# A change to a kernel

A Trainium2 kernel in Tile for eight cores. Each change is traced through the code before it is run; then its result is given, and at the end why.

## The inputs

From the reference program:

~~~python
kernel_name = 'mk_macaron_d1_jaxref_r8_44e826'
~~~

The reference program's inputs, by name, type and shape, before any split over the cores:

~~~text
L0_attn_x: bfloat16 [1, 2048, 128]
L0_attn_Wq: bfloat16 [128, 128]
L0_attn_bq: bfloat16 [128]
L0_attn_Wk: bfloat16 [128, 128]
L0_attn_bk: bfloat16 [128]
L0_attn_Wv: bfloat16 [128, 128]
L0_attn_bv: bfloat16 [128]
L0_attn_Wo: bfloat16 [128, 128]
L0_attn_bo: bfloat16 [128]
L0_ffn_ln1_w: bfloat16 [128]
L0_ffn_ln2_w: bfloat16 [128]
L0_ffn_wq: bfloat16 [128, 128]
L0_ffn_wk: bfloat16 [128, 64]
L0_ffn_wv: bfloat16 [128, 64]
L0_ffn_wo: bfloat16 [128, 128]
L0_ffn_router_w: bfloat16 [128, 8]
L0_ffn_w_gate: bfloat16 [8, 128, 448]
L0_ffn_w_up: bfloat16 [8, 128, 448]
L0_ffn_w_down: bfloat16 [8, 448, 128]
~~~

## The kernel

This version passes the check below.

~~~python
import numpy as np
import concourse.bass as bass
from concourse import mybir
F32 = mybir.dt.float32
BF16 = mybir.dt.bfloat16
F32R = mybir.dt.float32r
F16 = mybir.dt.float16
U32 = mybir.dt.uint32
ACT = mybir.ActivationFunctionType
ALU = mybir.AluOpType
GROUPS = [list(range(8))]
SHIFT = -30.0
def input_shard_spec():
    return {}
def _tables():
    tok = (np.arange(256)[None, :] * 8 + np.arange(8)[:, None]).astype(np.float32)
    d = np.arange(128) % 4
    inv = (np.float32(1.0) / np.float32(10000.0) ** (np.arange(0, 8, 2, dtype=np.float32) / np.float32(8))).astype(np.float32)
    inv2 = np.power(np.float32(10000.0), np.float32(-2.0) * np.arange(4, dtype=np.float32) / np.float32(8)).astype(np.float32)
    ang = tok[:, None, :] * inv[d][None, :, None]
    ang2 = tok[:, None, :] * inv2[d][None, :, None]
    fac = np.cos(ang2) + np.sin(ang2)
    r = np.arange(128) // 16
    jj = np.arange(128) % 16
    key = 8 * jj + r
    qry = 8 * np.arange(16)[None, :] + np.arange(8)[:, None]
    neg = np.where(key[None, None, :] <= qry[:, :, None], 0.0, -1.0e30)
    neg = np.tile(np.concatenate([neg, np.zeros_like(neg)], axis=1), (1, 4, 1))
    return np.concatenate([np.cos(ang), np.sin(ang), fac, neg], axis=2).astype(np.float32).reshape(1024, -1)
def _shared():
    p = np.arange(128)
    c = (p % 32) // 8
    ident = np.eye(128, dtype=np.float32)
    nmq = np.where(c == 2, -1.0, 0.0)[:, None]
    nmk = np.where(c == 1, -1.0, 0.0)[:, None]
    m2 = (c[:, None] == np.arange(4)[None, :]).astype(np.float32)
    iota = np.tile(np.arange(8, dtype=np.float32)[None, :], (128, 1))
    half = np.full((128, 2), -0.5)
    i16 = (p[:, None] % 32 == np.arange(32)[None, :] % 16).astype(np.float32)
    return np.concatenate([ident, nmq, nmk, m2, iota, half, i16, np.ones((128, 64))], axis=1).astype(np.float32)
def kernel(tc, ins, outs):
    K(tc, ins, outs).build()
class K:
    def __init__(self, tc, ins, outs):
        self.tc, self.nc, self.ins, self.out = tc, tc.nc, ins, outs[0]
    def build(self):
        tc = self.tc
        with (
            tc.sbuf_pool(name="cst", bufs=1) as self.cst,
            tc.sbuf_pool(name="wrk", bufs=2) as self.wrk,
            tc.psum_pool(name="pss", bufs=2) as self.pss,
            tc.psum_pool(name="pso", bufs=1) as self.pso,
            tc.psum_pool(name="psm", bufs=3) as self.psm,
        ):
            self.setup()
            bufs = [t[:] for t in self.kr.values()] + [t[:, 0:t.shape[1] - 32] for t in self.vt.values()] + [t[:] for t in self.ob]
            self.nsem = 0
            with tc.collective(replica_groups=GROUPS, shared_outs=bufs, sems=len(bufs)) as self.cc:
                with tc.manual_schedule():
                    self.main()
    def setup(self):
        nc, cst, ins = self.nc, self.cst, self.ins
        pid = nc.sync.partition_id()
        tab = nc.inline_tensor(_tables(), name="own_tab")
        shr = nc.inline_tensor(_shared(), name="own_shr")
        xv = ins["L0_attn_x"][0].rearrange("(x j r) d -> x j r d", r=8, j=128)
        self.xb = []
        for c in range(2):
            t = cst.tile([128, 1, 128], BF16, name=f"xb{c}")
            nc.sync.dma_start(out=t[:], in_=xv[c, :, bass.ds(pid, 1), :])
            self.xb.append(t)
        self.tabs = cst.tile([128, 896], F32, name="tabs")
        nc.sync.dma_start(out=self.tabs[:], in_=tab[bass.ds(pid * 128, 128), :])
        self.shrd = cst.tile([128, 240], F32, name="shrd")
        nc.scalar.dma_start(out=self.shrd[:], in_=shr[:, :])
        s = self.shrd
        self.idf = s[:, 0:128]
        self.nmq, self.nmk = s[:, 128:129], s[:, 129:130]
        self.m2 = s[:, 130:134]
        self.iota = s[:, 134:142]
        self.half = s[:, 142:144]
        self.idb = cst.tile([128, 128], BF16, name="idb")
        nc.vector.tensor_copy(self.idb[:], self.idf)
        self.i16 = cst.tile([128, 2, 16], BF16, name="i16")
        nc.vector.tensor_copy(self.i16[:].rearrange("p a b -> p (a b)"), s[:, 144:176])
        self.negm = cst.tile([128, 128], BF16, name="negm")
        def load(name, shape, view, eng=nc.scalar, dt=BF16):
            t = cst.tile(shape, dt, name="w_" + name)
            eng.dma_start(out=t[:], in_=view)
            return t
        g = ins
        wk = load("wk", [128, 64], g["L0_ffn_wk"][:, :])
        wq = load("wq", [128, 128], g["L0_ffn_wq"][:, :])
        self.wv = load("wv", [128, 64], g["L0_ffn_wv"][:, :])
        ln = cst.tile([128, 2], BF16, name="lnw_b")
        nc.scalar.dma_start(out=ln[:, 0:1], in_=g["L0_ffn_ln1_w"].rearrange("(p o) -> p o", o=1))
        nc.scalar.dma_start(out=ln[:, 1:2], in_=g["L0_ffn_ln2_w"].rearrange("(p o) -> p o", o=1))
        self.lnw = cst.tile([128, 2], F32, name="lnw")
        nc.vector.tensor_copy(self.lnw[:], ln[:])
        self.WK = cst.tile([128, 2, 2, 128], BF16, name="WK")
        self.WQ = cst.tile([128, 4, 2, 128], BF16, name="WQ")
        nc.vector.memset(self.WK[:], 0.0)
        nc.vector.memset(self.WQ[:], 0.0)
        def arrange(copy, neg, dst, src):
            n = dst.shape[1]
            for k in range(n):
                def bc(a, w):
                    return a.unsqueeze(2).broadcast_to((128, 4, 3, w))
                v0 = dst[:, k, 0, :].rearrange("p (i c d) -> p i c d", i=4, c=4)
                v1 = dst[:, k, 1, :].rearrange("p (i c d) -> p i c d", i=4, c=4)
                copy(v0[:, :, 0:3, :], bc(src[k], 8))
                neg(v1[:, :, 0:3, 0:4], bc(src[k][:, :, 4:8], 4))
                copy(v1[:, :, 0:3, 4:8], bc(src[k][:, :, 0:4], 4))
        self.load_late()
        kv = wk[:].rearrange("p (r i d) -> p r i d", r=2, i=4)
        qv = wq[:].rearrange("p (r i a d) -> p r a i d", r=2, i=4, a=2)
        arrange(nc.vector.tensor_copy, lambda o, i: nc.vector.tensor_scalar_mul(o, i, -1.0), self.WK[:], [kv[:, r] for r in range(2)])
        arrange(nc.scalar.copy, lambda o, i: nc.scalar.mul(o, i, -1.0), self.WQ[:], [qv[:, r, a] for r in range(2) for a in range(2)])
        self.ones = cst.tile([1, 128], BF16, name="ones")
        nc.vector.memset(self.ones[:], 1.0)
        self.zer = cst.tile([128, 512], BF16, name="zer")
        nc.vector.memset(self.zer[:], 0.0)
        self.shift = cst.tile([128, 1], F32, name="shift")
        nc.vector.memset(self.shift[:], SHIFT)
        self.kt, self.vt, self.kr = {}, {}, {}
        for L in range(3):
            for c in range(2):
                nk = 1 if L == 1 else 2
                hv = 16 if L == 1 else 8
                dt = (F32, F16, F32R)[L]
                self.kt[L, c] = cst.tile([128, nk * 8, 8, 16], F16, name=f"kt{L}{c}")
                self.kr[L, c] = cst.tile([128, 8, nk * 128], F16, name=f"kr{L}{c}")
                w = 8 * hv * 9
                self.vt[L, c] = cst.tile([128, w + 32], dt, name=f"vt{L}{c}")
                nc.gpsimd.memset(self.vt[L, c][:, w:w + 32].bitcast(F32) if L == 2 else self.vt[L, c][:, w:w + 32], 0.0)
        self.ob = [cst.tile([128, 8, 128], BF16, name=f"ob{c}") for c in range(2)]
    def load_late(self):
        nc, cst, g = self.nc, self.cst, self.ins
        def load(name, shape, view):
            t = cst.tile(shape, BF16, name="w_" + name)
            nc.sync.dma_start(out=t[:], in_=view)
            return t
        self.wo = load("wo", [128, 128], g["L0_ffn_wo"][:, :])
        self.rw = load("rw", [128, 8], g["L0_ffn_router_w"][:, :])
        self.wg = cst.tile([128, 8, 448], BF16, name="wg")
        self.wu = cst.tile([128, 8, 448], BF16, name="wu")
        self.wd = cst.tile([112, 8, 4, 128], BF16, name="wd")
        for h in range(2):
            e = slice(4 * h, 4 * h + 4)
            nc.sync.dma_start(out=self.wg[:, e, :], in_=g["L0_ffn_w_gate"][e].rearrange("e d m -> d e m"))
            nc.sync.dma_start(out=self.wu[:, e, :], in_=g["L0_ffn_w_up"][e].rearrange("e d m -> d e m"))
            nc.sync.dma_start(out=self.wd[:, e], in_=g["L0_ffn_w_down"][e].rearrange("e (m p) d -> p e m d", p=112))
        self.mats = [load(n, [128, 128], g["L0_attn_" + n][:, :]) for n in ("Wq", "Wk", "Wv", "Wo")]
        self.brow = cst.tile([1, 128], BF16, name="brow")
        nc.sync.dma_start(out=self.brow[:], in_=g["L0_attn_bo"].rearrange("(o p) -> o p", o=1))
        self.bcolb = cst.tile([128, 3], BF16, name="bcol_b")
        nc.sync.dma_start(out=self.bcolb[:, 2:3], in_=g["L0_attn_bv"].rearrange("(p o) -> p o", o=1))
        nc.sync.dma_start(out=self.bcolb[:, 0:1], in_=g["L0_attn_bq"].rearrange("(p o) -> p o", o=1))
        nc.sync.dma_start(out=self.bcolb[:, 1:2], in_=g["L0_attn_bk"].rearrange("(p o) -> p o", o=1))
    def prep_mid(self):
        nc, cst = self.nc, self.cst
        self.bcol = cst.tile([128, 2], F32, name="bcol")
        nc.gpsimd.tensor_copy(self.bcol[:], self.bcolb[:, 0:2])
        ps = self.psm.tile([128, 4, 128], BF16, name="mt", tag="m")
        for k in range(4):
            nc.tensor.transpose(ps[:, k, :], self.mats[k][:], self.idb[:])
        wt = cst.tile([128, 4, 128], BF16, name="wt")
        nc.vector.tensor_copy(wt[:], ps[:])
        self.T = {n: wt[:, k, :] for k, n in enumerate(("Wq", "Wk", "Wv", "Wo"))}
        pb = self.psm.tile([1, 128], F32, name="bps", tag="m")
        nc.tensor.matmul(pb[:], self.bcolb[:, 2:3], self.T["Wo"], start=True, stop=False)
        nc.tensor.matmul(pb[:], self.ones[:, 0:1], self.brow[:], start=False, stop=True)
        self.bo2 = cst.tile([1, 2, 128], F16, name="bo2")
        nc.vector.tensor_copy(self.bo2[:, 0, :], pb[:])
        nc.vector.tensor_tensor(self.bo2[:, 1, :], pb[:], self.bo2[:, 0, :], op=ALU.subtract)
    def gather(self, out, src, pat):
        sem = self.cc.sems[self.nsem]
        self.nsem += 1
        inc = self.cc.remote_dma_broadcast_einops(out, src, remote_sem=sem, repeat=pat)
        self.cc.wait_inc(sem, inc, acquire=[out])
    def reorder(self, L, c, copy):
        copy(
            self.kt[L, c][:].rearrange("p q r j -> p r q j"),
            self.kr[L, c][:].rearrange("p r (q j) -> p r q j", j=16),
        )
    def ln_scales(self, x):
        nc, w = self.nc, self.wrk
        st = w.tile([128, 6], F32, name="bst")
        nc.vector.bn_stats(st[:], x)
        mv = w.tile([128, 2], F32, name="bmv")
        nc.vector.bn_aggr(mv[:], st[:])
        ve = w.tile([128, 2], F32, name="bve")
        nc.vector.tensor_scalar(ve[:, 0:1], mv[:, 1:2], 1e-5, None, ALU.add)
        nc.vector.tensor_scalar(ve[:, 1:2], mv[:, 1:2], 1.0 + 1e-6, 1e-11, ALU.mult, ALU.add)
        sc = w.tile([128, 2], F32, name="bsc")
        nc.gpsimd.tensor_tensor(sc[:], ve[:], self.half, op=ALU.pow)
        return mv, sc
    def split_T(self, h, wcol, tagp):
        nc, w = self.nc, self.wrk
        ps = self.psm.tile([128, 128], F32, name="tps", tag="m")
        nc.tensor.transpose(ps[:], h, self.idf)
        t = w.tile([128, 2, 128], F16, name="hT_" + tagp)
        if wcol is None:
            nc.vector.tensor_copy(t[:, 0, :], ps[:])
            nc.vector.tensor_tensor(t[:, 1, :], ps[:], t[:, 0, :], op=ALU.subtract)
        else:
            nc.vector.tensor_scalar(t[:, 0, :], ps[:], wcol, None, ALU.mult)
            nc.vector.scalar_tensor_tensor(t[:, 1, :], ps[:], wcol, t[:, 0, :], ALU.mult, ALU.subtract)
        return t
    def pre_ffn(self, L, c, x, order):
        nc, w = self.nc, self.wrk
        mv, sc = self.ln_scales(x)
        yield
        h = w.tile([128, 128], F32, name="h")
        nc.vector.tensor_scalar(h[:], x, mv[:, 0:1], sc[:, 1:2], ALU.subtract, ALU.mult)
        yield
        hT = self.split_T(h[:], self.lnw[:, 0:1], "q")
        yield
        cs = self.tabs[:, c * 128:c * 128 + 128]
        sn = self.tabs[:, 256 + c * 128:256 + c * 128 + 128]
        def rope(W, ks, nm, out):
            n = len(ks)
            t = []
            for rot in range(2):
                ps = self.psm.tile([128, n, 128], F32, name="rps", tag="m")
                for i, k in enumerate(ks):
                    for s in range(2):
                        nc.tensor.matmul(ps[:, i, :], W[:, k, rot, :], hT[:, s, :], start=s == 0, stop=s == 1)
                tt = w.tile([128, n, 128], F32, name=f"rt{rot}_{n}")
                tb = (cs if rot == 0 else sn).unsqueeze(1).broadcast_to((128, n, 128))
                nc.vector.tensor_tensor(tt[:], ps[:], tb, op=ALU.mult)
                t.append(tt)
            yield
            nc.vector.tensor_tensor(t[0][:], t[0][:], t[1][:], op=ALU.add)
            hi = w.tile([128, n, 128], F16, name=f"rhi{n}")
            (nc.scalar.copy if L == 0 and c == 0 else nc.vector.tensor_copy)(hi[:], t[0][:])
            nc.vector.scalar_tensor_tensor(out, hi[:], nm, t[0][:], ALU.mult, ALU.add)
            yield
        for what in order:
            if what == "k":
                kk = w.tile([128, 2, 128], F16, name="kloc")
                yield from rope(self.WK, (0, 1), self.nmk, kk[:])
                self.gather(self.kr[L, c][:], kk[:].rearrange("p n j -> p (n j)"), "R p f -> S p R f")
            elif what == "v":
                psv = self.psm.tile([16, 8, 64], F32, name="vps", tag="m")
                for b in range(8):
                    for s in range(2):
                        nc.tensor.matmul(psv[:, b, :], hT[:, s, b * 16:b * 16 + 16], self.wv[:], start=s == 0, stop=s == 1)
                yield
                vl = w.tile([16, 8 * 8, 9], F32R if L == 2 else F32, name=f"vloc{L}")
                nc.vector.tensor_copy(vl[:, :, 8:9], self.shrd[0:16, 176:240].unsqueeze(2))
                (nc.scalar.copy if L == 0 else nc.vector.tensor_copy)(vl[:, :, 0:8], psv[:].rearrange("p b (h d) -> p (b h) d", d=8))
                self.gather(self.vt[L, c][:, 0:576], vl[:].rearrange("p a b -> p (a b)"), "R p f -> S (R p) f")
                yield
            else:
                q = w.tile([128, 4, 128], F16, name=f"qloc{c}")
                for hf in range(2):
                    yield from rope(self.WQ, (2 * hf, 2 * hf + 1), self.nmq, q[:, 2 * hf:2 * hf + 2, :])
                self.q[L, c] = q
        xl = w.tile([128, 128], F32, name=f"xl{c}")
        nc.vector.tensor_scalar(xl[:], x, mv[:, 0:1], sc[:, 0:1], ALU.subtract, ALU.mult)
        self.res[L, c] = xl[:]
        yield
    def pre_mha(self, L, c, x):
        nc, w = self.nc, self.wrk
        mv, sc = self.ln_scales(x)
        yield
        h = w.tile([128, 128], F32, name="h")
        nc.vector.tensor_scalar(h[:], x, mv[:, 0:1], sc[:, 0:1], ALU.subtract, ALU.mult)
        yield
        ps = self.psm.tile([128, 128], F32, name="tps", tag="m")
        nc.tensor.transpose(ps[:], h[:], self.idf)
        hT = w.tile([128, 128], F16, name="hT_m")
        nc.vector.tensor_copy(hT[:], ps[:])
        yield
        fac = self.tabs[:, 512 + c * 128:512 + c * 128 + 128]
        psq = self.psm.tile([128, 2, 128], F32, name="qps", tag="m")
        nc.tensor.matmul(psq[:, 0, :], self.T["Wk"], hT[:], start=True, stop=True)
        nc.tensor.matmul(psq[:, 1, :], self.T["Wq"], hT[:], start=True, stop=True)
        kk = w.tile([128, 128], F16, name="kloc2")
        nc.vector.scalar_tensor_tensor(kk[:], psq[:, 0, :], self.bcol[:, 1:2], fac, ALU.add, ALU.mult)
        self.gather(self.kr[L, c][:], kk[:], "R p f -> S p R f")
        qf = w.tile([128, 128], F16, name="qf")
        nc.vector.scalar_tensor_tensor(qf[:], psq[:, 1, :], self.bcol[:, 0:1], fac, ALU.add, ALU.mult)
        q = w.tile([128, 4, 128], F16, name=f"qloc{c}")
        for g in range(4):
            nc.vector.tensor_scalar(q[:, g, :], qf[:], self.m2[:, g:g + 1], None, ALU.mult)
        self.q[L, c] = q
        yield
        vl = w.tile([16, 8 * 16, 9], F16, name="vloc2")
        nc.gpsimd.memset(vl[:, :, 8:9], 1.0)
        for hb in range(2):
            psv = self.psm.tile([16, 4, 128], F32, name="vps", tag="m")
            for b in range(4):
                bb = hb * 4 + b
                nc.tensor.matmul(psv[:, b, :], hT[:, bb * 16:bb * 16 + 16], self.T["Wv"], start=True, stop=True)
            nc.vector.tensor_copy(vl[:, hb * 64:hb * 64 + 64, 0:8], psv[:].rearrange("p b (h d) -> p (b h) d", d=8))
            yield
        self.gather(self.vt[L, c][:, 0:1152], vl[:].rearrange("p a b -> p (a b)"), "R p f -> S (R p) f")
        self.res[L, c] = x
        yield
    def attn(self, L, c):
        nc, w = self.nc, self.wrk
        mid = L == 1
        pdt = (F32, BF16, F32R)[L]
        na = 1 if mid else 2
        q = self.q[L, c]
        if (L, c) not in self.o:
            self.zero(L, c)
        o = self.o[L, c]
        if mid:
            own, other = [range(0, 4), range(4, 8)], [range(0, 4), range(4, 8)]
        else:
            own, other = [range(0, 2), range(2, 4), range(4, 8)], [range(k, k + 2) for k in range(0, 8, 2)]
        scale = float(1.0 / np.sqrt(np.float32(8)))
        order = []
        if c == 1:
            order += [([(0, b) for b in f], g) for f in other for g in range(0, 4, na)]
        order += [([(c, b) for b in f], g) for f in own for g in range(0, 4, na)]
        steps = []
        for f, g in order:
            segs, off = [], 0
            for (kc, b) in f:
                q0 = 16 * b if kc == c else 0
                segs.append((kc, b, q0, off, 128 - q0, kc == c))
                off += na * (128 - q0)
            steps.append((g, segs, off))
        seen = set()
        def need(kc):
            if kc not in seen:
                seen.add(kc)
                if (L, kc) not in self.ordered:
                    self.ordered.add((L, kc))
                    self.reorder(L, kc, nc.vector.tensor_copy)
        def cols(t, n):
            if na == 1:
                return t.unsqueeze(1)
            return t.rearrange("p (a n) -> p a n", a=na)
        def segs_small(st):
            return st[1][0][5]
        def scores(st, pr):
            g, segs, tot = st
            need(segs[0][0])
            s = self.pss.tile([128, 2, 512], F32, name="s", tag="s")
            for (kc, b, q0, off, n, dg) in segs:
                for hd in range(2):
                    i = 2 * pr + hd
                    kl = self.kt[L, kc][32 * i:32 * i + 32, b if mid else 8 * (g // 2) + b].rearrange("p r j -> p (r j)")
                    nc.tensor.matmul(cols(s[:, hd, off:off + na * n], n), kl, q[32 * i:32 * i + 32, g:g + na, q0:128], start=True, stop=not dg)
                if dg:
                    for hd in range(2):
                        i = 2 * pr + hd
                        nc.tensor.matmul(
                            cols(s[:, hd, off:off + na * n], n)[:, :, 0:16], self.negm[32 * i:32 * i + 16, :],
                            self.i16[32 * i:32 * i + 16, 0:na, :], start=False, stop=True,
                        )
            p = w.tile([128, 2, 512], pdt, name=f"p{L}", tag="pm" if mid else "p", bufs=6)
            nc.scalar.activation(p[:, :, 0:tot], s[:, :, 0:tot], ACT.Exp, scale=scale, bias=self.shift[:])
            return p
        def back(st, pp, half):
            g, segs, tot = st
            m = (len(segs) + 1) // 2
            for (kc, b, q0, off, n, dg) in segs[m * half:m * half + m]:
                for i in range(4):
                    hidx = 4 * i + g if mid else (g // 2) * 4 + i
                    nh = 16 if mid else 8
                    c0 = (b * nh + hidx) * 9
                    nc.tensor.matmul(
                        o[32 * i:32 * i + 32, g:g + na, q0:128], self.vt[L, kc][:, c0:c0 + 32],
                        cols(pp[i // 2][:, i % 2, off:off + na * n], n), start=False, stop=False, skip_group_check=True,
                    )
        last = None
        for st in steps:
            pp = []
            for pr in range(2):
                pp.append(scores(st, pr))
                if last is not None:
                    back(*last, pr)
                tot = st[2]
                self.cols += tot * (4 if L == 0 or (L == 2 and segs_small(st)) else 1) // 2 + tot // 4
                self.warm(o, self.fill[L, c] - self.cols)
                self.cols = 0
                yield
            last = (st, pp)
        back(*last, 0)
        back(*last, 1)
    def zero(self, L, c):
        o = self.pso.tile([128, 4, 128], F32, name="o", tag="o")
        self.o[L, c] = o
        self.nc.tensor.matmul(o[:].rearrange("p a b -> p (a b)"), self.zer[0:1, 0:128], self.zer[0:1, :], start=True, stop=False, skip_group_check=True)
    def warm(self, o, n):
        while n > 0:
            k = min(n, 512)
            n -= k
            self.nc.tensor.matmul(
                o[:].rearrange("p a b -> p (a b)")[:, 0:k], self.zer[:, 0:128], self.zer[:, 0:k],
                start=False, stop=False, skip_group_check=True,
            )
    def post(self, L, c):
        nc, w = self.nc, self.wrk
        o, xres = self.o[L, c], self.res[L, c]
        mid = L == 1
        ot = w.tile([128, 4, 128], F32, name="ot")
        nc.vector.tensor_copy(ot[:], o[:])
        yield
        ps = self.psm.tile([128, 4, 4, 32], F32, name="ops", tag="m")
        for g in range(4):
            nc.tensor.transpose(ps[:, g].rearrange("p a b -> p (a b)"), ot[:, g, :], self.idf)
        rc = w.tile([128, 16], F32, name="rc")
        pv = ps[:].rearrange("p g i d -> p (g i) d")
        nc.vector.reciprocal(rc[:], pv[:, :, 8])
        ao = w.tile([128, 128], F32, name="ao")
        rv = rc[:].rearrange("p (g i) -> p g i", i=4).unsqueeze(3).broadcast_to((128, 4, 4, 8))
        if mid:
            nc.vector.tensor_tensor(ao[:].rearrange("p (i g d) -> p g i d", i=4, g=4), ps[:, :, :, 0:8], rv, op=ALU.mult)
        else:
            av = ao[:].rearrange("p (r i a d) -> p r a i d", r=2, i=4, a=2)
            for r in range(2):
                gs = slice(2 * r, 2 * r + 2)
                nc.vector.tensor_tensor(av[:, r], ps[:, gs, :, 0:8], rv[:, gs], op=ALU.mult)
        yield
        aT = self.split_T(ao[:], None, "o")
        yield
        px = self.psm.tile([128, 128], F32, name="xps", tag="m")
        wo = self.T["Wo"] if mid else self.wo[:]
        if mid:
            nc.tensor.matmul(px[:], self.ones[:], self.bo2[:, 0, :], start=True, stop=False)
            nc.tensor.matmul(px[:], self.ones[:], self.bo2[:, 1, :], start=False, stop=False)
        nc.tensor.matmul(px[:], aT[:, 0, :], wo, start=not mid, stop=False)
        nc.tensor.matmul(px[:], aT[:, 1, :], wo, start=False, stop=True)
        x1 = w.tile([128, 128], F32, name=f"x1_{c}")
        nc.vector.tensor_tensor(x1[:], px[:], xres, op=ALU.add)
        self.x1[c] = x1
        if mid:
            self.xs[c] = x1
        yield
    def moe(self, L, c):
        nc, w = self.nc, self.wrk
        x, x1 = self.xs[c], self.x1[c]
        st = w.tile([128, 6], F32, name="bst")
        nc.vector.bn_stats(st[:], x1[:])
        mv = w.tile([128, 2], F32, name="bmv")
        nc.vector.bn_aggr(mv[:], st[:])
        ms = w.tile([128, 1], F32, name="ms")
        nc.vector.tensor_scalar(ms[:], mv[:, 0:1], mv[:, 0:1], 1e-6, ALU.mult, ALU.add)
        nc.vector.tensor_tensor(ms[:], ms[:], mv[:, 1:2], op=ALU.add)
        rr = w.tile([128, 1], F32, name="rr")
        nc.gpsimd.tensor_tensor(rr[:], ms[:], self.half[:, 0:1], op=ALU.pow)
        yield
        hf = w.tile([128, 128], F32, name="hf")
        nc.vector.tensor_scalar(hf[:], x1[:], rr[:], None, ALU.mult)
        yield
        hT = self.split_T(hf[:], self.lnw[:, 1:2], "m")
        yield
        pl = self.psm.tile([128, 8], F32, name="lps", tag="m")
        nc.tensor.matmul(pl[:], hT[:, 0, :], self.rw[:], start=True, stop=False)
        nc.tensor.matmul(pl[:], hT[:, 1, :], self.rw[:], start=False, stop=True)
        lg = w.tile([128, 8], F32, name="lg")
        nc.vector.tensor_copy(lg[:], pl[:])
        acc = w.tile([128, 128], F32, name=f"acc{c}")
        we = w.tile([128, 8], F32, name="we")
        def route():
            ma = w.tile([128, 8], F32, name="ma")
            mb = w.tile([128, 8], F32, name="mb")
            ia = w.tile([128, 8], U32, name="ia")
            ib = w.tile([128, 8], U32, name="ib")
            nc.vector.max(ma[:], lg[:])
            nc.vector.max_index(ia[:], ma[:], lg[:])
            fi = w.tile([128, 2], F32, name="fi")
            nc.vector.tensor_copy(fi[:, 0:1], ia[:, 0:1])
            l2 = w.tile([128, 8], F32, name="l2")
            nc.vector.tensor_scalar(l2[:], self.iota, fi[:, 0:1], -3.0e38, ALU.is_equal, ALU.mult)
            nc.vector.tensor_tensor(l2[:], l2[:], lg[:], op=ALU.add)
            nc.vector.max(mb[:], l2[:])
            nc.vector.max_index(ib[:], mb[:], l2[:])
            nc.vector.tensor_copy(fi[:, 1:2], ib[:, 0:1])
            df = w.tile([128, 1], F32, name="df")
            nc.vector.tensor_tensor(df[:], mb[:, 0:1], ma[:, 0:1], op=ALU.subtract)
            e2 = w.tile([128, 1], F32, name="e2")
            nc.scalar.activation(e2[:], df[:], ACT.Exp)
            yield
            den = w.tile([128, 1], F32, name="den")
            nc.vector.tensor_scalar(den[:], e2[:], 4.0, 4.0, ALU.mult, ALU.add)
            wt2 = w.tile([128, 2], F32, name="wt2")
            nc.vector.reciprocal(wt2[:, 0:1], den[:])
            nc.vector.tensor_tensor(wt2[:, 1:2], wt2[:, 0:1], e2[:], op=ALU.mult)
            wb = w.tile([128, 8], F32, name="wb")
            nc.vector.tensor_scalar(we[:], self.iota, fi[:, 0:1], wt2[:, 0:1], ALU.is_equal, ALU.mult)
            nc.vector.tensor_scalar(wb[:], self.iota, fi[:, 1:2], wt2[:, 1:2], ALU.is_equal, ALU.mult)
            nc.vector.tensor_tensor(we[:], we[:], wb[:], op=ALU.add)
            nc.vector.scalar_tensor_tensor(acc[:], x1[:], 0.5, x[:], ALU.mult, ALU.add)
            yield
        ns = 2 if L == 0 else 1
        def down(e, a2s):
            py = self.psm.tile([128, 128], F32, name="yps", tag="m")
            for m in range(4):
                for s in range(ns):
                    nc.tensor.matmul(py[:], a2s[m // 2][:, m % 2, s, :], self.wd[:, e, m, :], start=m == 0 and s == 0, stop=m == 3 and s == ns - 1)
            nc.vector.scalar_tensor_tensor(acc[:], py[:], we[:, e:e + 1], acc[:], ALU.mult, ALU.add)
        rt = route()
        last, lag = None, []
        for e in range(8):
            a2s = []
            for hf_ in range(2):
                ps = self.psm.tile([112, 2, 2, 128], F32, name="gps", tag="m")
                for k, W in enumerate((self.wg, self.wu)):
                    for m in range(2):
                        mm = (2 * hf_ + m) * 112
                        for s in range(ns):
                            nc.tensor.matmul(ps[:, k, m, :], W[:, e, mm:mm + 112], hT[:, s, :], start=s == 0, stop=s == ns - 1)
                th = w.tile([112, 2, 128], F32, name="th")
                nc.scalar.activation(th[:], ps[:, 0], ACT.Tanh, scale=0.5)
                if e == 0:
                    next(rt)
                a1 = w.tile([112, 2, 128], F32, name="a1")
                nc.vector.scalar_tensor_tensor(a1[:], th[:], 1.0, ps[:, 0], ALU.add, ALU.mult)
                if L == 0:
                    af = w.tile([112, 2, 128], F32, name="af", bufs=3)
                    nc.vector.tensor_tensor(af[:], a1[:], ps[:, 1], op=ALU.mult)
                    a2 = w.tile([112, 2, 2, 128], F16, name="a2_0", bufs=8)
                    nc.gpsimd.tensor_copy(a2[:, :, 0, :], af[:])
                    nc.gpsimd.tensor_tensor(a2[:, :, 1, :], af[:], a2[:, :, 0, :], op=ALU.subtract)
                else:
                    a2 = w.tile([112, 2, 1, 128], BF16, name="a2_2", bufs=6)
                    nc.vector.tensor_tensor(a2[:, :, 0, :], a1[:], ps[:, 1], op=ALU.mult)
                a2s.append(a2)
                self.cols += 512 * ns
                if hf_ == 1 and e >= 2 - (L == 2):
                    down(*lag.pop(0))
                    self.cols += 512 * ns
                yield
            lag.append((e, a2s))
        while lag:
            down(*lag.pop(0))
            yield
        self.xs[c] = acc
        yield
    def store(self, c):
        nc, w = self.nc, self.wrk
        ol = w.tile([128, 128], BF16, name="oloc")
        nc.vector.tensor_copy(ol[:], self.xs[c][:])
        self.gather(self.ob[c][:], ol[:], "R p f -> S p R f")
        ov = self.out[0].rearrange("(x j r) d -> x j r d", r=8, j=128)
        nc.sync.dma_start(out=ov[c], in_=self.ob[c][:])
        yield
    def weave(self, main, side, ratio, lead=0):
        due = 0.0
        alive = True
        for k, _ in enumerate(main):
            if k < lead:
                continue
            due += ratio
            while due >= 1.0 and alive:
                due -= 1.0
                alive = next(side, "end") != "end"
        for _ in side:
            pass
    def chain(self, *gens):
        for g in gens:
            yield from g()
    def main(self):
        nc, cst = self.nc, self.cst
        self.x1 = {}
        self.fill = {k: 1000 for k in ((0, 0), (0, 1), (1, 0), (1, 1), (2, 0), (2, 1))}
        self.cols = 0
        self.q, self.o, self.res, self.ordered = {}, {}, {}, set()
        self.xs = []
        for c in range(2):
            x = cst.tile([128, 128], F32, name=f"x0_{c}")
            nc.vector.tensor_copy(x[:], self.xb[c][:, 0, :])
            self.xs.append(x)
        self.zero(0, 0)
        for k, _ in enumerate(self.pre_ffn(0, 0, self.xs[0][:], "kvq")):
            if k >= 3:
                self.warm(self.o[0, 0], 1024)
        self.warm(self.o[0, 0], 2048)
        nc.vector.tensor_copy(self.negm[:], self.tabs[:, 768:896])
        A = lambda f, *a: (lambda: f(*a))
        self.weave(self.attn(0, 0), self.pre_ffn(0, 1, self.xs[1][:], "kvq"), 1.0)
        def side():
            yield from self.post(0, 0)
            self.prep_mid()
            yield
            yield from self.moe(0, 0)
            yield from self.pre_mha(1, 0, self.xs[0][:])
        self.weave(self.attn(0, 1), side(), 1.2)
        def side():
            yield from self.post(0, 1)
            yield from self.moe(0, 1)
            yield from self.pre_mha(1, 1, self.xs[1][:])
        def main():
            yield from self.attn(1, 0)
            yield from self.post(1, 0)
            yield from self.pre_ffn(2, 0, self.xs[0][:], "kvq")
        self.weave(main(), side(), 1.2)
        self.weave(self.attn(1, 1), iter(()), 1.0)
        def side():
            yield from self.post(1, 1)
            yield from self.pre_ffn(2, 1, self.xs[1][:], "qkv")
        self.weave(self.attn(2, 0), side(), 1.0)
        def side():
            yield from self.post(2, 0)
            yield from self.moe(2, 0)
            yield from self.store(0)
        self.weave(self.attn(2, 1), side(), 0.9)
        for g in (self.post(2, 1), self.moe(2, 1), self.store(1)):
            for _ in g:
                pass
~~~

## The check

Each version is built for the chip and then run in the instruction-level simulator with its race detector on. The run must end, and the outputs must be finite and agree with the reference within bounds. A version can fail by a data race, a semaphore race, a deadlock, NaN or inf, wrong values, a read of memory that it has not written, or a refusal by the build. The simulator fills memory that was never written with NaN and refuses most reads of bytes that still belong to an earlier tile. Tile gives a tile its slot at its first write; tiles of one tag take their slots in the order in which the code first writes them, while other ready work may be reordered; a deadlock over slots is found when the kernel is built.

## Change 1, to the kernel above

~~~diff
--- before.py
+++ after.py
@@ -26,7 +26,9 @@
     qry = 8 * np.arange(16)[None, :] + np.arange(8)[:, None]
     neg = np.where(key[None, None, :] <= qry[:, :, None], 0.0, -1.0e30)
     neg = np.tile(np.concatenate([neg, np.zeros_like(neg)], axis=1), (1, 4, 1))
-    return np.concatenate([np.cos(ang), np.sin(ang), fac, neg], axis=2).astype(np.float32).reshape(1024, -1)
+    cs, sn = np.cos(ang), np.sin(ang)
+    rope = [cs[:, :, :128], sn[:, :, :128], cs[:, :, 128:], sn[:, :, 128:]]
+    return np.concatenate(rope + [fac, neg], axis=2).astype(np.float32).reshape(1024, -1)
 def _shared():
     p = np.arange(128)
     c = (p % 32) // 8
@@ -37,7 +39,7 @@
     iota = np.tile(np.arange(8, dtype=np.float32)[None, :], (128, 1))
     half = np.full((128, 2), -0.5)
     i16 = (p[:, None] % 32 == np.arange(32)[None, :] % 16).astype(np.float32)
-    return np.concatenate([ident, nmq, nmk, m2, iota, half, i16, np.ones((128, 64))], axis=1).astype(np.float32)
+    return np.concatenate([ident, nmq, nmk, m2, iota, half, i16, np.ones((128, 64)), np.full((128, 1), np.e)], axis=1).astype(np.float32)
 def kernel(tc, ins, outs):
     K(tc, ins, outs).build()
 class K:
@@ -65,13 +67,14 @@
         shr = nc.inline_tensor(_shared(), name="own_shr")
         xv = ins["L0_attn_x"][0].rearrange("(x j r) d -> x j r d", r=8, j=128)
         self.xb = []
+        self.tabs = cst.tile([128, 896], F32, name="tabs")
         for c in range(2):
             t = cst.tile([128, 1, 128], BF16, name=f"xb{c}")
             nc.sync.dma_start(out=t[:], in_=xv[c, :, bass.ds(pid, 1), :])
             self.xb.append(t)
-        self.tabs = cst.tile([128, 896], F32, name="tabs")
-        nc.sync.dma_start(out=self.tabs[:], in_=tab[bass.ds(pid * 128, 128), :])
-        self.shrd = cst.tile([128, 240], F32, name="shrd")
+            lo, hi = (0, 256) if c == 0 else (256, 896)
+            nc.sync.dma_start(out=self.tabs[:, lo:hi], in_=tab[bass.ds(pid * 128, 128), lo:hi])
+        self.shrd = cst.tile([128, 241], F32, name="shrd")
         nc.scalar.dma_start(out=self.shrd[:], in_=shr[:, :])
         s = self.shrd
         self.idf = s[:, 0:128]
@@ -92,11 +95,13 @@
         wk = load("wk", [128, 64], g["L0_ffn_wk"][:, :])
         wq = load("wq", [128, 128], g["L0_ffn_wq"][:, :])
         self.wv = load("wv", [128, 64], g["L0_ffn_wv"][:, :])
-        ln = cst.tile([128, 2], BF16, name="lnw_b")
-        nc.scalar.dma_start(out=ln[:, 0:1], in_=g["L0_ffn_ln1_w"].rearrange("(p o) -> p o", o=1))
-        nc.scalar.dma_start(out=ln[:, 1:2], in_=g["L0_ffn_ln2_w"].rearrange("(p o) -> p o", o=1))
-        self.lnw = cst.tile([128, 2], F32, name="lnw")
-        nc.vector.tensor_copy(self.lnw[:], ln[:])
+        self.lnw = []
+        for k in (1, 2):
+            ln = cst.tile([128, 1], BF16, name=f"lnwb{k}")
+            nc.scalar.dma_start(out=ln[:], in_=g[f"L0_ffn_ln{k}_w"].rearrange("(p o) -> p o", o=1))
+            lf = cst.tile([128, 1], F32, name=f"lnw{k}")
+            nc.gpsimd.tensor_copy(lf[:], ln[:])
+            self.lnw.append(lf[:])
         self.WK = cst.tile([128, 2, 2, 128], BF16, name="WK")
         self.WQ = cst.tile([128, 4, 2, 128], BF16, name="WQ")
         nc.vector.memset(self.WK[:], 0.0)
@@ -111,7 +116,6 @@
                 copy(v0[:, :, 0:3, :], bc(src[k], 8))
                 neg(v1[:, :, 0:3, 0:4], bc(src[k][:, :, 4:8], 4))
                 copy(v1[:, :, 0:3, 4:8], bc(src[k][:, :, 0:4], 4))
-        self.load_late()
         kv = wk[:].rearrange("p (r i d) -> p r i d", r=2, i=4)
         qv = wq[:].rearrange("p (r i a d) -> p r a i d", r=2, i=4, a=2)
         arrange(nc.vector.tensor_copy, lambda o, i: nc.vector.tensor_scalar_mul(o, i, -1.0), self.WK[:], [kv[:, r] for r in range(2)])
@@ -142,11 +146,14 @@
             return t
         self.wo = load("wo", [128, 128], g["L0_ffn_wo"][:, :])
         self.rw = load("rw", [128, 8], g["L0_ffn_router_w"][:, :])
+        hold = self.kt[0, 0][0:112, 0, 0, 0:1]
         self.wg = cst.tile([128, 8, 448], BF16, name="wg")
         self.wu = cst.tile([128, 8, 448], BF16, name="wu")
         self.wd = cst.tile([112, 8, 4, 128], BF16, name="wd")
         for h in range(2):
             e = slice(4 * h, 4 * h + 4)
+            for t in (self.wg[0:112, 4 * h, 0:1], self.wu[0:112, 4 * h, 0:1], self.wd[:, 4 * h, 0, 0:1]):
+                nc.gpsimd.tensor_copy(t, hold)
             nc.sync.dma_start(out=self.wg[:, e, :], in_=g["L0_ffn_w_gate"][e].rearrange("e d m -> d e m"))
             nc.sync.dma_start(out=self.wu[:, e, :], in_=g["L0_ffn_w_up"][e].rearrange("e d m -> d e m"))
             nc.sync.dma_start(out=self.wd[:, e], in_=g["L0_ffn_w_down"][e].rearrange("e (m p) d -> p e m d", p=112))
@@ -214,10 +221,10 @@
         h = w.tile([128, 128], F32, name="h")
         nc.vector.tensor_scalar(h[:], x, mv[:, 0:1], sc[:, 1:2], ALU.subtract, ALU.mult)
         yield
-        hT = self.split_T(h[:], self.lnw[:, 0:1], "q")
-        yield
-        cs = self.tabs[:, c * 128:c * 128 + 128]
-        sn = self.tabs[:, 256 + c * 128:256 + c * 128 + 128]
+        hT = self.split_T(h[:], self.lnw[0], "q")
+        yield
+        cs = self.tabs[:, c * 256:c * 256 + 128]
+        sn = self.tabs[:, c * 256 + 128:c * 256 + 256]
         def rope(W, ks, nm, out):
             n = len(ks)
             t = []
@@ -254,9 +261,10 @@
                 yield
             else:
                 q = w.tile([128, 4, 128], F16, name=f"qloc{c}")
+                self.q[L, c] = q
                 for hf in range(2):
                     yield from rope(self.WQ, (2 * hf, 2 * hf + 1), self.nmq, q[:, 2 * hf:2 * hf + 2, :])
-                self.q[L, c] = q
+                self.qdone.add((L, c))
         xl = w.tile([128, 128], F32, name=f"xl{c}")
         nc.vector.tensor_scalar(xl[:], x, mv[:, 0:1], sc[:, 0:1], ALU.subtract, ALU.mult)
         self.res[L, c] = xl[:]
@@ -286,6 +294,8 @@
         for g in range(4):
             nc.vector.tensor_scalar(q[:, g, :], qf[:], self.m2[:, g:g + 1], None, ALU.mult)
         self.q[L, c] = q
+        self.qdone.add((L, c))
+        self.res[L, c] = x
         yield
         vl = w.tile([16, 8 * 16, 9], F16, name="vloc2")
         nc.gpsimd.memset(vl[:, :, 8:9], 1.0)
@@ -299,24 +309,23 @@
         self.gather(self.vt[L, c][:, 0:1152], vl[:].rearrange("p a b -> p (a b)"), "R p f -> S (R p) f")
         self.res[L, c] = x
         yield
-    def attn(self, L, c):
+    def attn(self, L, c, wide):
         nc, w = self.nc, self.wrk
         mid = L == 1
         pdt = (F32, BF16, F32R)[L]
-        na = 1 if mid else 2
+        na = 2
         q = self.q[L, c]
         if (L, c) not in self.o:
             self.zero(L, c)
         o = self.o[L, c]
-        if mid:
-            own, other = [range(0, 4), range(4, 8)], [range(0, 4), range(4, 8)]
-        else:
-            own, other = [range(0, 2), range(2, 4), range(4, 8)], [range(k, k + 2) for k in range(0, 8, 2)]
+        own, other = [range(0, 2), range(2, 4), range(4, 8)], [range(k, k + 2) for k in range(0, 8, 2)]
         scale = float(1.0 / np.sqrt(np.float32(8)))
         order = []
         if c == 1:
             order += [([(0, b) for b in f], g) for f in other for g in range(0, 4, na)]
-        order += [([(c, b) for b in f], g) for f in own for g in range(0, 4, na)]
+            order += [([(c, b) for b in f], g) for f in own for g in range(0, 4, na)]
+        else:
+            order += [([(c, b) for b in f], g) for g in range(0, 4, na) for f in own]
         steps = []
         for f, g in order:
             segs, off = [], 0
@@ -333,76 +342,86 @@
                     self.ordered.add((L, kc))
                     self.reorder(L, kc, nc.vector.tensor_copy)
         def cols(t, n):
-            if na == 1:
-                return t.unsqueeze(1)
             return t.rearrange("p (a n) -> p a n", a=na)
-        def segs_small(st):
-            return st[1][0][5]
-        def scores(st, pr):
+        def scores(st, prs):
             g, segs, tot = st
             need(segs[0][0])
-            s = self.pss.tile([128, 2, 512], F32, name="s", tag="s")
+            ss = {pr: self.pss.tile([128, 2, 512], F32, name="s", tag="s") for pr in prs}
             for (kc, b, q0, off, n, dg) in segs:
                 for hd in range(2):
-                    i = 2 * pr + hd
-                    kl = self.kt[L, kc][32 * i:32 * i + 32, b if mid else 8 * (g // 2) + b].rearrange("p r j -> p (r j)")
-                    nc.tensor.matmul(cols(s[:, hd, off:off + na * n], n), kl, q[32 * i:32 * i + 32, g:g + na, q0:128], start=True, stop=not dg)
+                    for pr in prs:
+                        i = 2 * pr + hd
+                        kl = self.kt[L, kc][32 * i:32 * i + 32, b if mid else 8 * (g // 2) + b].rearrange("p r j -> p (r j)")
+                        nc.tensor.matmul(cols(ss[pr][:, hd, off:off + na * n], n), kl, q[32 * i:32 * i + 32, g:g + na, q0:128], start=True, stop=not dg)
                 if dg:
                     for hd in range(2):
-                        i = 2 * pr + hd
-                        nc.tensor.matmul(
-                            cols(s[:, hd, off:off + na * n], n)[:, :, 0:16], self.negm[32 * i:32 * i + 16, :],
-                            self.i16[32 * i:32 * i + 16, 0:na, :], start=False, stop=True,
-                        )
-            p = w.tile([128, 2, 512], pdt, name=f"p{L}", tag="pm" if mid else "p", bufs=6)
-            nc.scalar.activation(p[:, :, 0:tot], s[:, :, 0:tot], ACT.Exp, scale=scale, bias=self.shift[:])
-            return p
+                        for pr in prs:
+                            i = 2 * pr + hd
+                            nc.tensor.matmul(
+                                cols(ss[pr][:, hd, off:off + na * n], n)[:, :, 0:16], self.negm[32 * i:32 * i + 16, :],
+                                self.i16[32 * i:32 * i + 16, 0:na, :], start=False, stop=True,
+                            )
+            out = []
+            for pr in prs:
+                p = w.tile([128, 2, 512], pdt, name=f"p{L}", tag="pm" if mid else "p", bufs=6)
+                nc.scalar.activation(p[:, :, 0:tot], ss[pr][:, :, 0:tot], ACT.Exp, scale=scale, bias=self.shift[:])
+                out.append(p)
+            return out
         def back(st, pp, half):
             g, segs, tot = st
             m = (len(segs) + 1) // 2
             for (kc, b, q0, off, n, dg) in segs[m * half:m * half + m]:
                 for i in range(4):
-                    hidx = 4 * i + g if mid else (g // 2) * 4 + i
-                    nh = 16 if mid else 8
-                    c0 = (b * nh + hidx) * 9
+                    if mid:
+                        continue
+                    c0 = (b * 8 + (g // 2) * 4 + i) * 9
                     nc.tensor.matmul(
                         o[32 * i:32 * i + 32, g:g + na, q0:128], self.vt[L, kc][:, c0:c0 + 32],
                         cols(pp[i // 2][:, i % 2, off:off + na * n], n), start=False, stop=False, skip_group_check=True,
                     )
+                for a in range(na if mid else 0):
+                    for i in range(4):
+                        c0 = (b * 16 + 4 * i + g + a) * 9
+                        nc.tensor.matmul(
+                            o[32 * i:32 * i + 32, g + a, q0:128], self.vt[L, kc][:, c0:c0 + 32],
+                            pp[i // 2][:, i % 2, off + a * n:off + a * n + n], start=False, stop=False, skip_group_check=True,
+                        )
         last = None
-        for st in steps:
-            pp = []
+        for k, st in enumerate(steps):
+            if k + 2 < len(steps):
+                need(steps[k + 2][1][0][0])
+            both = wide
+            pp = scores(st, (0, 1)) if both else []
             for pr in range(2):
-                pp.append(scores(st, pr))
+                if not both:
+                    pp += scores(st, (pr,))
                 if last is not None:
                     back(*last, pr)
-                tot = st[2]
-                self.cols += tot * (4 if L == 0 or (L == 2 and segs_small(st)) else 1) // 2 + tot // 4
+                self.cols += st[2] * (4 if L == 0 or (L == 2 and st[1][0][5]) else 1) // 2 + st[2] // 4
                 self.warm(o, self.fill[L, c] - self.cols)
                 self.cols = 0
                 yield
             last = (st, pp)
         back(*last, 0)
         back(*last, 1)
+        self.ot[L, c] = w.tile([128, 4, 128], F32, name="ot")
+        nc.vector.tensor_copy(self.ot[L, c][:], o[:])
     def zero(self, L, c):
         o = self.pso.tile([128, 4, 128], F32, name="o", tag="o")
         self.o[L, c] = o
         self.nc.tensor.matmul(o[:].rearrange("p a b -> p (a b)"), self.zer[0:1, 0:128], self.zer[0:1, :], start=True, stop=False, skip_group_check=True)
-    def warm(self, o, n):
+    def warm(self, o, n, fresh=False):
         while n > 0:
             k = min(n, 512)
             n -= k
             self.nc.tensor.matmul(
                 o[:].rearrange("p a b -> p (a b)")[:, 0:k], self.zer[:, 0:128], self.zer[:, 0:k],
-                start=False, stop=False, skip_group_check=True,
+                start=fresh, stop=fresh, skip_group_check=True,
             )
     def post(self, L, c):
         nc, w = self.nc, self.wrk
-        o, xres = self.o[L, c], self.res[L, c]
+        ot, xres = self.ot[L, c], self.res[L, c]
         mid = L == 1
-        ot = w.tile([128, 4, 128], F32, name="ot")
-        nc.vector.tensor_copy(ot[:], o[:])
-        yield
         ps = self.psm.tile([128, 4, 4, 32], F32, name="ops", tag="m")
         for g in range(4):
             nc.tensor.transpose(ps[:, g].rearrange("p a b -> p (a b)"), ot[:, g, :], self.idf)
@@ -450,7 +469,7 @@
         hf = w.tile([128, 128], F32, name="hf")
         nc.vector.tensor_scalar(hf[:], x1[:], rr[:], None, ALU.mult)
         yield
-        hT = self.split_T(hf[:], self.lnw[:, 1:2], "m")
+        hT = self.split_T(hf[:], self.lnw[1], "m")
         yield
         pl = self.psm.tile([128, 8], F32, name="lps", tag="m")
         nc.tensor.matmul(pl[:], hT[:, 0, :], self.rw[:], start=True, stop=False)
@@ -477,10 +496,11 @@
             df = w.tile([128, 1], F32, name="df")
             nc.vector.tensor_tensor(df[:], mb[:, 0:1], ma[:, 0:1], op=ALU.subtract)
             e2 = w.tile([128, 1], F32, name="e2")
-            nc.scalar.activation(e2[:], df[:], ACT.Exp)
-            yield
+            nc.gpsimd.tensor_tensor(e2[:], self.shrd[:, 240:241], df[:], op=ALU.pow)
+            yield
+            sc = 2.0 if L == 2 and c == 1 else 4.0
             den = w.tile([128, 1], F32, name="den")
-            nc.vector.tensor_scalar(den[:], e2[:], 4.0, 4.0, ALU.mult, ALU.add)
+            nc.vector.tensor_scalar(den[:], e2[:], sc, sc, ALU.mult, ALU.add)
             wt2 = w.tile([128, 2], F32, name="wt2")
             nc.vector.reciprocal(wt2[:, 0:1], den[:])
             nc.vector.tensor_tensor(wt2[:, 1:2], wt2[:, 0:1], e2[:], op=ALU.mult)
@@ -498,8 +518,24 @@
                     nc.tensor.matmul(py[:], a2s[m // 2][:, m % 2, s, :], self.wd[:, e, m, :], start=m == 0 and s == 0, stop=m == 3 and s == ns - 1)
             nc.vector.scalar_tensor_tensor(acc[:], py[:], we[:, e:e + 1], acc[:], ALU.mult, ALU.add)
         rt = route()
-        last, lag = None, []
-        for e in range(8):
+        last = L == 2 and c == 1
+        lag = []
+        if last:
+            next(rt)
+            next(rt)
+            for e in range(8):
+                ps = self.pss.tile([112, 2, 4, 128], F32, name="gpl", tag="s")
+                for k, W in enumerate((self.wg, self.wu)):
+                    for m in range(4):
+                        nc.tensor.matmul(ps[:, k, m, :], W[:, e, m * 112:m * 112 + 112], hT[:, 0, :], start=True, stop=True)
+                a1 = w.tile([112, 4, 128], F32, name="a1l")
+                nc.scalar.activation(a1[:], ps[:, 0], ACT.Silu)
+                a2 = w.tile([112, 4, 1, 128], BF16, name="a2l")
+                nc.vector.tensor_tensor(a2[:, :, 0, :], a1[:], ps[:, 1], op=ALU.mult)
+                if lag:
+                    down(*lag.pop(0))
+                lag.append((e, [a2[:, 0:2], a2[:, 2:4]]))
+        for e in range(0 if last else 8):
             a2s = []
             for hf_ in range(2):
                 ps = self.psm.tile([112, 2, 2, 128], F32, name="gps", tag="m")
@@ -508,11 +544,11 @@
                         mm = (2 * hf_ + m) * 112
                         for s in range(ns):
                             nc.tensor.matmul(ps[:, k, m, :], W[:, e, mm:mm + 112], hT[:, s, :], start=s == 0, stop=s == ns - 1)
+                a1 = w.tile([112, 2, 128], F32, name="a1")
                 th = w.tile([112, 2, 128], F32, name="th")
                 nc.scalar.activation(th[:], ps[:, 0], ACT.Tanh, scale=0.5)
                 if e == 0:
                     next(rt)
-                a1 = w.tile([112, 2, 128], F32, name="a1")
                 nc.vector.scalar_tensor_tensor(a1[:], th[:], 1.0, ps[:, 0], ALU.add, ALU.mult)
                 if L == 0:
                     af = w.tile([112, 2, 128], F32, name="af", bufs=3)
@@ -557,11 +593,11 @@
             pass
     def chain(self, *gens):
         for g in gens:
-            yield from g()
+            yield from g
     def main(self):
         nc, cst = self.nc, self.cst
-        self.x1 = {}
-        self.fill = {k: 1000 for k in ((0, 0), (0, 1), (1, 0), (1, 1), (2, 0), (2, 1))}
+        self.x1, self.ot, self.qdone = {}, {}, set()
+        self.fill = {(0, 0): 0, (0, 1): 0, (1, 0): 1000, (1, 1): 0, (2, 0): 0, (2, 1): 0}
         self.cols = 0
         self.q, self.o, self.res, self.ordered = {}, {}, {}, set()
         self.xs = []
@@ -570,39 +606,60 @@
             nc.vector.tensor_copy(x[:], self.xb[c][:, 0, :])
             self.xs.append(x)
         self.zero(0, 0)
-        for k, _ in enumerate(self.pre_ffn(0, 0, self.xs[0][:], "kvq")):
-            if k >= 3:
+        pre00 = self.pre_ffn(0, 0, self.xs[0][:], "kvq")
+        for k in range(9):
+            next(pre00)
+            if k in (4, 6, 8):
                 self.warm(self.o[0, 0], 1024)
-        self.warm(self.o[0, 0], 2048)
+        self.warm(self.o[0, 0], 512)
         nc.vector.tensor_copy(self.negm[:], self.tabs[:, 768:896])
-        A = lambda f, *a: (lambda: f(*a))
-        self.weave(self.attn(0, 0), self.pre_ffn(0, 1, self.xs[1][:], "kvq"), 1.0)
+        self.ordered.add((0, 0))
+        self.reorder(0, 0, nc.vector.tensor_copy)
+        self.load_late()
+        self.weave(self.attn(0, 0, False), self.chain(pre00, self.pre_ffn(0, 1, self.xs[1][:], "kvq")), 1.34)
         def side():
             yield from self.post(0, 0)
             self.prep_mid()
             yield
             yield from self.moe(0, 0)
             yield from self.pre_mha(1, 0, self.xs[0][:])
-        self.weave(self.attn(0, 1), side(), 1.2)
+        self.weave(self.attn(0, 1, True), side(), 1.2)
         def side():
             yield from self.post(0, 1)
             yield from self.moe(0, 1)
-            yield from self.pre_mha(1, 1, self.xs[1][:])
-        def main():
-            yield from self.attn(1, 0)
+            yield from self.until(pre11)
+        pre11 = self.late(lambda: self.pre_mha(1, 1, self.xs[1][:]), (1, 1))
+        self.weave(self.attn(1, 0, False), side(), 2.0)
+        def side():
+            yield from pre11
             yield from self.post(1, 0)
             yield from self.pre_ffn(2, 0, self.xs[0][:], "kvq")
-        self.weave(main(), side(), 1.2)
-        self.weave(self.attn(1, 1), iter(()), 1.0)
+            for _ in range(4):
+                yield
+            self.ordered.add((2, 0))
+            self.reorder(2, 0, nc.vector.tensor_copy)
+            yield
+        self.weave(self.attn(1, 1, False), side(), 1.0)
         def side():
             yield from self.post(1, 1)
-            yield from self.pre_ffn(2, 1, self.xs[1][:], "qkv")
-        self.weave(self.attn(2, 0), side(), 1.0)
+            yield from self.until(pre21)
+        pre21 = self.late(lambda: self.pre_ffn(2, 1, self.xs[1][:], "qkv"), (2, 1))
+        self.weave(self.attn(2, 0, True), side(), 1.0)
         def side():
+            yield from pre21
             yield from self.post(2, 0)
             yield from self.moe(2, 0)
             yield from self.store(0)
-        self.weave(self.attn(2, 1), side(), 0.9)
-        for g in (self.post(2, 1), self.moe(2, 1), self.store(1)):
-            for _ in g:
-                pass
+        self.weave(self.attn(2, 1, True), side(), 1.2)
+        junk = self.psm.tile([128, 4, 128], F32, name="junk", tag="m")
+        for k, _ in enumerate(self.chain(self.post(2, 1), self.moe(2, 1), self.store(1))):
+            if k < 7:
+                self.warm(junk, 768, fresh=True)
+    def late(self, make, key):
+        yield key
+        yield from make()
+    def until(self, gen):
+        key = next(gen)
+        while key not in self.qdone:
+            next(gen)
+            yield
~~~

### Trace

1. Hunks in order.
- `_tables`: columns become cos0, sin0, cos1, sin1, fac, neg. `_shared`: a 241st column holding e.
- `setup`: `tabs` loads as 0:256 and 256:896; `shrd` is [128, 241]; `lnw` is two [128, 1] tiles copied on GpSimd; `load_late` leaves `setup`.
- `load_late`: one-element GpSimd copies from `kt[0, 0]` into `wg`, `wu`, `wd` precede their DMAs.
- `pre_ffn`, `pre_mha`: new table offsets, `self.q` published early, `qdone` added, `res` set earlier.
- `attn`: `na = 2` at every layer, g outer for c = 0, `scores` over a tuple of pairs, tag "s" taken twice when `wide`, reorder two steps ahead, `ot` copied at the end.
- `warm`: `fresh`. `post`: takes `self.ot`.
- `moe`: e2 by `pow`; the last call uses Silu on [112, 2, 4, 128] PSUM tiles of tag "s".
- `main`: partial `pre00`, `late`/`until`, new weaves, and `junk` in tag "m".

2. Tables. Widths are 4·128 + 256 + 128 = 896. For c = 1, cos is read at 256:384 and sin at 384:512; `rope` puts `cs[:, :, 128:]` and `sn[:, :, 128:]` exactly there. `fac` stays at 512 and neg at 768. The shared columns are 176 up to i16, ones at 176:240, e at 240. The readers agree with the writers.

3. Does `load_late` read something unwritten? `hold = self.kt[0, 0][0:112, 0, 0, 0:1]` is written by `self.reorder(0, 0, nc.vector.tensor_copy)`, called just before `self.load_late()`. The three targets are [112, 1] in SBUF, legal for GpSimd. The DMAs then overwrite whole expert halves, e = 0..3 and 4..7, so no placeholder survives. First users are `wo` in `post(0, 0)`, then `mats` in `prep_mid` and `wg` in `moe`, all in the weave of `attn(0, 1)`. Could the wait for the gather be circular? The gather of `kr[0, 0]` is issued at the sixth `next(pre00)`, before the reorder, on every core; nothing in it waits on these weights.

4. How far does `pre00` get in nine steps? Its yields are: 1 scales, 2 h, 3 hT, 4 and 5 for k, 6 and 7 for v, 8 and 9 for q half 0, 10 and 11 for half 1, 12 xl. `self.q[0, 0]` exists at step 8, and q[:, 0:2] is written at 9. `attn(0, 0)` orders g = 0 for its first three steps. The weave at 1.34 gives step 10 after yield 0 and step 11 after yield 1 (0.34 + 1.34 = 1.68). So q[:, 2:4] is written before step 1, well ahead of step 3, the first with g = 2. The same tile carries the dependency.

5. Mid layer with `na = 2`. The masked q of g and g+1 meet the same kt block b. Widths: own steps 2·(128+112) = 480, 2·(96+80) = 352, 2·(64+48+32+16) = 320; other steps 512. All fit one bank. In `back`, c0 = (b·16 + 4i + g + a)·9; the largest is 127·9 = 1143, ending at 1175 of 1184. The moving slice `off + a * n` matches `cols`' (a n) layout. The output `o[.., g + a, q0:128]` is n wide. Values agree.

6. Can two row tiles share a PSUM bank in `scores`? The Trainium skill's PSUM page forbids concurrent writes from different row tiles into one bank. Head i = 2·pr + hd writes `ss[pr][:, hd]`, each 2 KiB, so all four i have their own bank. Does `first_mm` harm an open group? In a bank the sequence is score with start, mask without, next segment with start: the mask lands on bits just set, and clearing bits keeps finished data. Interleaving pr changes the bank, so the groups do not meet.

7. Slots of "s": two tiles of two banks. A wide step takes both, and both are freed by the preceding step's Exp, already issued. Tag "p" has 6 slots with at most 4 live. Banks total 4 + 1 + 3 = 8. `o` has one slot: `ot` is copied when attn ends, before the next `zero`, and `post` reads only `ot`. No cycle appears.

8. `late`/`until`. For pre11, four advances after the key reach `qdone.add((1, 1))`; its `kr` gather is already issued. Left are two V halves and the `vt[1, 1]` gather, taken as the first three side steps of `attn(1, 1)`. Chunk 1 is first read after 8 other steps, 16 yields; `need` fires for it at k = 6. For pre21 ("qkv"), the eighth advance adds qdone; `kr` is gathered on the tenth, `vt` on the eleventh. In `attn(2, 1)` at 1.2 per yield both precede k = 6. The lambda reads `self.xs[1]` only after `moe(0, 1)` or `post(1, 1)` has set it. Semaphores: 6 + 6 + 2 gathers against 14 in `bufs`, each used once.

9. Reorder of `kr[2, 0]` comes in the side of `attn(1, 1)` after `pre_ffn(2, 0)` gathered it; the side tail is drained anyway. `qloc` has two slots per chunk, and no third generation is written while the first is read. Closed.

10. Last `moe`. Previously (tanh + 1)·g is 2·silu, with 1/(4 + 4·e2); Silu drops the 2, so sc = 2.0 preserves the product. `next(rt)` twice covers both yields, so `we` and `acc` are written before `down`. e2 = e^df stands in for Exp; df ≤ 0 and the base is positive, so no NaN. GpSimd operands are SBUF only. Bank 0 of `gpl` feeds Silu, bank 1 VectorE. `a2l` has two slots: a2(e+1) needs `down(e-1)`, issued in trip e, so it progresses.

11. Does `junk` starve tag "m"? It is first written after `ops`, at k = 0, and last at k = 6, after all eight `down` calls (post yields 0–2, moe 3–5, last down 6). It holds one of three slots meanwhile. Slots come from a free pool, and the code in that span needs at most one tile with another behind it: tps, xps, pl, py in turn, each evacuated by an earlier-issued VectorE instruction. Two slots suffice. `junk` is never read, and `fresh` starts with `first_mm`, width 512 then 256 in one bank.

12. Space. Constants come to about 96,700 B per partition. Work tiles are about 98,900 B including new `a1l` (4096) and `a2l` (2048). The total is near 191 KiB before padding, against about 208 KiB usable on the Trainium skill's SBUF page. No refusal follows.

13. Weighing. No fault was found. The riskiest access is the `vt[1, 1]` read by `back` while its gather is postponed into the same weave; the first three side steps issue it 13 yields before chunk 1 is scored. The second is `junk`, closed by the two remaining slots. The forecast is a pass, with residual doubt on slot handling around `junk`.

Verdict before the run: it passes the check (chance of passing: 82 in 100).

### Result

The version passed the check.

## Why change 1 passed

A near version read memory that it had not written, or went out of bounds:

~~~text
concourse.bass_interp.WorkerFailure: Worker process crashed during simulation: 1 (exit code 1), 2 (exit code 1), 3 (exit code 1), 4 (exit code 1), 5 (exit code 1), 6 (exit code 1), 7 (exit code 1), 8 (exit code 1)
Worker 1 raised RuntimeError: Attempt to read data for psum tensor junk_4446 (id: 270) accessed memory that's potentially conflicting with
- yps_4281 (line 509, id: 262)
(The other workers' errors are in this
~~~

From that version to this one (the hunks that bear on the fault; 8 others are left out):

~~~diff
--- before.py
+++ after.py
@@ -405,5 +411,5 @@
         self.o[L, c] = o
         self.nc.tensor.matmul(o[:].rearrange("p a b -> p (a b)"), self.zer[0:1, 0:128], self.zer[0:1, :], start=True, stop=False, skip_group_check=True)
-    def warm(self, o, n):
+    def warm(self, o, n, fresh=False):
         while n > 0:
             k = min(n, 512)
@@ -411,5 +417,5 @@
             self.nc.tensor.matmul(
                 o[:].rearrange("p a b -> p (a b)")[:, 0:k], self.zer[:, 0:128], self.zer[:, 0:k],
-                start=False, stop=False, skip_group_check=True,
+                start=fresh, stop=fresh, skip_group_check=True,
             )
     def post(self, L, c):
@@ -650,5 +655,5 @@
         for k, _ in enumerate(self.chain(self.post(2, 1), self.moe(2, 1), self.store(1))):
             if k < 7:
-                self.warm(junk, 768)
+                self.warm(junk, 768, fresh=True)
     def late(self, make, key):
         yield key
~~~

The place where it could most easily break is `junk`, a fresh tile of tag "m" declared just before the last chain and first written at that chain's first yield. Its slot still holds bytes of an earlier tile, and its only accesses are the warm matmuls.

In the near version the call is `self.warm(junk, 768)`, and `warm` issues `start=False`. By the Trainium skill's PSUM page, a matmul without `first_mm` adds to the old data where the `has_written` bit is set, so it takes in what is there. The message shows the simulator treating it as a read: "Attempt to read data for psum tensor junk_4446 ... potentially conflicting with - yps_4281". That `yps` is a tile of `down`, which shares tag "m"; likely the one of `moe(2, 0)`.

This version passes `fresh=True`, so `start=fresh, stop=fresh` opens both pieces, 512 and 256 columns, as overwrites. No old byte enters, and no instruction takes `junk` as an input; the warm matmuls only write it.

The other calls keep `start=False` and are safe because `zero` has already written all of `o` with `start=True`.

The remaining risk is the publication of `self.q` before `rope` fills it. `until` waits on `qdone`, added only after both halves for pre21, and after q's four masks for pre11. `attn(0, 0)` has no such wait: there the weave at 1.34 writes the second half before step 1, as step 4 counts.

On a chip. No chip run of this version is shown, and a pass in the simulator leaves that open.

The trace in hindsight. The forecast was right. Step 11 decided it: it placed `junk` in tag "m" and stated that "`fresh` starts with `first_mm`", but used this only in passing. Step 13 then closed `junk` "by the two remaining slots". Slots are not what the near run broke on; the line that closes it is `start=fresh`. The yield counts in steps 4, 8 and 11, the widths in step 5 and the 14 semaphores recount correctly.
Step 12: "about 98,900 B" recounts to about 99,600 B, and the total to nearly 192 KiB, still below the limit.
The pass settles the doubt about `junk` slots, since a deadlock over slots is found when the kernel is built, and, for the simulator, the accumulation order of steps 5 and 6.

To carry over. When dummy matmuls are moved onto a new PSUM tile, check that the first write to each region uses `start=True`; with `start=False`, where the `has_written` bit is set, the simulator counts a read of whatever tile last held the slot.
